# A change to a kernel

A Trainium2 kernel in raw Bass. Each change is traced through the code before it is run; then its result is given, and at the end why.

## The kernel

This version passes the check below. Parts that the changes do not touch are left out, as marked.

~~~python
from contextlib import ExitStack
import concourse.bass as bass
from concourse import mybir
F32 = mybir.dt.float32
F32R = mybir.dt.float32r
ALU = mybir.AluOpType
ACT = mybir.ActivationFunctionType
AX = mybir.AxisListType
P = 128
PATCH = 16
ALPHA = 100.0
ATTN_EPS = 1e-10
# ... lines 13 to 16 left out
class Chain:
    def __init__(self, eng, sem, turn=0, per_turn=0):
        self.eng, self.sem, self.turn, self.per_turn, self.n = eng, sem, turn, per_turn, 0
    def done(self, ins):
        ins.then_inc(self.sem, 1)
        self.n += 1
    def settle(self):
        self.eng.wait_ge(self.sem, self.turn * self.per_turn + self.n)
    def end(self):
        assert self.n == self.per_turn, (self.n, self.per_turn)
def stand(eng, idle):
    eng.sem_inc(idle, 1)
def early_fusion(nc, x, txt, tok_w, tok_b, w_qkv, w_proj, b_proj, gfc1_w, gfc1_b, gfc2_w, gfc2_b,
                 W1, b1, W2, b2, ln_g, ln_b, tv_W1, tv_b1, tv_W2, tv_b2, tv_ln_g, tv_ln_b, out):
    B, C, IMG, _ = x.shape
    HP = IMG // PATCH
    NPATCH = HP * HP
    S = NPATCH + txt.shape[1]
    SE = S + S % 2
    D = tok_w.shape[0]
    DC = D // P
    HEADS, HD = 8, 64
    E, F, _ = tv_W1.shape
    CI = C * PATCH
    HALF = HP // 2
    TILES = [(0, HALF * HP), (HALF * HP, HALF * HP), (NPATCH, S - NPATCH)]
    NT = len(TILES)
    CHUNKS = F // P
    GROUPS = B // GROUP
    TURNS = B // 2
    def scratch(name, shape, dtype=F32):
        return nc.dram_tensor(name, shape, dtype, kind="Internal").ap()
    h2_dram = scratch("h2_scratch", (B, S, D))
    x2_dram = scratch("x2_scratch", (B, P, 2, DC, SE))
    gh_dram = scratch("gh_scratch", (B, P, DC))
# ... lines 52 to 56 left out
    with ExitStack() as whole:
        in_use = []
        def sem(name):
            in_use.append(nc.alloc_semaphore(name))
            return in_use[-1]
# ... lines 62 to 65 left out
        def pair(name):
            return [sem(f"{name}{p}") for p in range(2)]
        ps = whole.enter_context(nc.psum_tensor("ps", [P, 8, 512], F32))
        ident = whole.enter_context(nc.sbuf_tensor("ident", [P, P], F32))
# ... lines 70 to 73 left out
def prepare_and_attend(env):
    (nc, sem, pair, end_phase, ps, ident, norm_gain, x, txt, tok_w, tok_b, w_qkv, w_proj, b_proj, gfc1_w, gfc1_b,
     W1, W2, ln_g, ln_b, tv_ln_g, tv_ln_b, h2_dram, x2_dram, gh_dram, w1_dram, w2_dram) = [env[k] for k in (
         "nc sem pair end_phase ps ident norm_gain x txt tok_w tok_b w_qkv w_proj b_proj gfc1_w gfc1_b "
         "W1 W2 ln_g ln_b tv_ln_g tv_ln_b h2_dram x2_dram gh_dram w1_dram w2_dram").split()]
    S, SE, D, DC, HEADS, HD, E, F, CI, HP, HALF, TILES, NT, TURNS, C, IMG = [env[k] for k in (
        "S SE D DC HEADS HD E F CI HP HALF TILES NT TURNS C IMG").split()]
    PAIRS_J = PATCH // 2
    HA = HD + 1
    with ExitStack() as scope:
        def sb(name, shape, dt=F32):
            return scope.enter_context(nc.sbuf_tensor(name, shape, dt))
        tok_wT = sb("tok_wT", [2 * CI, PAIRS_J, D])
        tok_bias = sb("tok_bias", [P, D])
        proj_bias = sb("proj_bias", [P, D])
        norm_bias = sb("norm_bias", [P, D])
        gate_bias = sb("gate_bias", [P, DC])
        ones = sb("ones", [P, P])
        wq = sb("wq", [P, 2, DC, D], F32R)
        wv = sb("wv", [P, 2, DC, D], F32R)
        wp = sb("wp", [P, 2, DC, D], F32R)
        wg = sb("wg", [P, 2, DC, D], F32R)
        with ExitStack() as inner:
            def sbi(name, shape, dt=F32):
                return inner.enter_context(nc.sbuf_tensor(name, shape, dt))
# ... lines 99 to 115 left out
            with nc.Block() as block:
# ... lines 117 to 159 left out
                def _(act):
# ... lines 161 to 163 left out
                    for n, (src, dst, k) in enumerate(pieces):
# ... lines 165 to 167 left out
                        nc.scalar.copy(base_high[:], raw_base[:]).then_inc(base_h, 1)
                        act.wait_ge(base_split, n + 1)
                        act.dma_start(flat(dst[0], k), base_high[:].bitcast(F32)).then_inc(base_out, 16)
                        act.dma_start(flat(dst[1], k), base_low[:].bitcast(F32)).then_inc(base_out, 16)
                @block.vector
                def _(dve):
# ... lines 174 to 179 left out
                    for ec in range(DC):
                        dve.tensor_copy(tok_perm[:, ec, :, :],
                                        raw_tok[:, ec, :].rearrange("p (ci j) -> p j ci", j=PATCH)).then_inc(perm_ready, 1)
                    for dc in range(DC):
                        dve.wait_ge(prep_pe, PAIRS_J + dc + 1)
                        split([wg[:, k, dc, :] for k in range(2)], ps[:, dc, :])
                    dve.wait_ge(ld_qkv, 16)
                    for dc in range(DC):
                        for kv, w in enumerate((wq, wv)):
                            cols = raw_qkv[:, dc, :].rearrange("p (d kv h) -> p kv h d", kv=2, h=HEADS)[:, kv]
# ... lines 190 to 193 left out
                    for own, loaded in ((norm_gain, ld_tvg), (norm_bias, ld_tvb)):
                        dve.wait_ge(loaded, 16)
                        for e in range(1, E):
                            mine.settle()
                            mine.done(dve.tensor_tensor(tv_norm[:, 0, :], tv_norm[:, 0, :], tv_norm[:, e, :], ALU.add))
                        mine.settle()
                        mine.done(dve.scalar_tensor_tensor(tv_norm[:, 0, :], own[:], -float(E), tv_norm[:, 0, :],
                                                           ALU.mult, ALU.add))
                        mine.settle()
                        dve.scalar_tensor_tensor(own[:], tv_norm[:, 0, :], LN_MERGE, own[:], ALU.mult,
                                                 ALU.add).then_inc(tv_used, 1)
                    for n in range(len(pieces)):
                        dve.wait_ge(base_h, n + 1)
                        dve.tensor_tensor(base_low[:], raw_base[:], base_high[:].bitcast(F32),
                                          ALU.subtract).then_inc(base_split, 1)
        end_phase()
        patches = [sb(f"patches{t}", [2 * CI, HALF, IMG]) for t in range(2)]
# ... lines 211 to 223 stand in the diff
        std = [sb(f"std{p}", [P, NT]) for p in range(2)]
        rstd = [sb(f"rstd{p}", [P, NT]) for p in range(2)]
        norm2 = [sb(f"norm2_{p}", [P, NT]) for p in range(2)]
        top = [sb(f"top{p}", [P, 1]) for p in range(2)]
        top_all = [sb(f"top_all{p}", [P, 1]) for p in range(2)]
        qsq = [sb(f"qsq{p}", [P, NT, HEADS]) for p in range(2)]
        root_a = [sb(f"root_a{p}", [P, HEADS]) for p in range(2)]
        root_b = [sb(f"root_b{p}", [P, 1]) for p in range(2)]
        inv = [sb(f"inv{p}", [P, HEADS]) for p in range(2)]
# ... lines 233 to 259 stand in the diff
                    for shift in range(2):
                        for c in range(C):
                            at = shift * CI + c * PATCH
                            sp.dma_start(patches[t][at:at + PATCH, :, 0:IMG - shift],
# ... lines 264 to 497 stand in the diff
                        mine.settle()
                        stand(dve, idle)
                        for t, (at, n) in enumerate(TILES):
# ... lines 501 to 552 stand in the diff
                        mine.done(dve.reciprocal(inv[p][:], inv[p][:]))
                        mine.settle()
                        mine.done(dve.tensor_scalar(exp_scale[p][:], inv[p][:], 2.0 * ALPHA, None, ALU.mult))
                        mine.done(dve.tensor_scalar(neg_scale[p][:], inv[p][:], -ALPHA, None, ALU.mult))
                        mine.settle()
# ... lines 558 to 605 stand in the diff
         "nc sem pair end_phase ps ident norm_gain gfc2_w gfc2_b b1 b2 tv_W1 tv_b1 tv_W2 tv_b2 out "
         "h2_dram x2_dram gh_dram w1_dram w2_dram gate_dram bias1_dram bias2_dram").split()]
    S, SE, D, DC, E, F, B, TILES, NT, CHUNKS, GROUPS = [env[k] for k in (
        "S SE D DC E F B TILES NT CHUNKS GROUPS").split()]
    MERGE_BANKS = 8
    QUARTERS = 4
    J1 = P // STRIPE // QUARTERS
    J2 = D // STRIPE // QUARTERS
    with ExitStack() as scope:
        def sb(name, shape, dt=F32):
            return scope.enter_context(nc.sbuf_tensor(name, shape, dt))
        pick1 = sb("pick1", [P, STRIPE, GROUP], F32R)
        pick2 = sb("pick2", [P, STRIPE, GROUP], F32R)
        with ExitStack() as inner:
            def sbi(name, shape, dt=F32):
                return inner.enter_context(nc.sbuf_tensor(name, shape, dt))
# ... lines 622 to 629 left out
            tokens = sbi("tokens", [1, B])
# ... lines 631 to 643 left out
            mix_ld, gh_ld, mix_dve, mix_pe, mix_out = sem("mix_ld"), sem("gh_ld"), sem("mix_dve"), sem("mix_pe"), sem("mix_out")
            reps_ready, gates_ready, mix_ready = sem("reps_ready"), sem("gates_ready"), sem("mix_ready")
            with nc.Block() as block:
                @block.sync
                def _(sp):
                    with nc.allow_non_contiguous_dma(reason="gate sums and biases, once"):
                        sp.dma_start(raw_gfc2[:], gfc2_w).then_inc(mix_ld, 16)
                        sp.dma_start(gate_row[:], gfc2_b.rearrange("(a e) -> a e", a=1)).then_inc(mix_ld, 16)
                        sp.dma_start(hidden[:], gh_dram.rearrange("b p m -> p b m")).then_inc(gh_ld, 16)
# ... lines 653 to 684 left out
                def _(dve):
# ... lines 686 to 690 left out
                    for m in range(DC):
                        cols = gfc2T[:, m, :]
# ... lines 693 to 731 left out
        gates = sb("gates", [P, 2, P])
# ... lines 733 to 1039 left out
~~~

## The check

Each version is built for the chip and then run in the instruction-level simulator with its race detector on. The run must end, and the outputs must be finite and agree with the reference within bounds. A version can fail by a data race, a semaphore race, a deadlock, NaN or inf, wrong values, a read of memory that it has not written, or a refusal by the build. The simulator fills memory that was never written with NaN and refuses most reads of bytes that still belong to an earlier tile.

## Change 1, to the kernel above

~~~diff
--- before.py
+++ after.py
@@ -211,13 +211,15 @@
         h = [sb(f"h{p}", [P, NT, D]) for p in range(2)]
         rows = [sb(f"rows{p}", [P, NT, D]) for p in range(2)]
         xT = [sb(f"xT{p}", [P, 2, DC, SE], F32R) for p in range(2)]
-        q = [sb(f"q{p}", [P, NT, HEADS, HA]) for p in range(2)]
-        v = [sb(f"v{p}", [P, NT, HEADS, HA]) for p in range(2)]
-        q_keys = sb("q_keys", [HA, HEADS, S])
-        q_queries = sb("q_queries", [HA, HEADS, SE])
+        v = [sb(f"v{p}", [P, NT, HEADS, P]) for p in range(2)]
+        q_keys = sb("q_keys", [P, HEADS, SE])
+        q_queries = sb("q_queries", [P, HEADS, SE])
+        pick_squares = sb("pick_squares", [P, 2])
         PROBS = 4
         probs = sb("probs", [P, PROBS, NT, SE])
-        squares = sb("squares", [P, D])
+        denoms = sb("denoms", [P, 2, SE])
+        inv_denoms = sb("inv_denoms", [P, 2, SE])
+        attn = sb("attn", [P, 2, SE])
         stats = [sb(f"stats{p}", [P, NT, 6]) for p in range(2)]
         moments = [sb(f"moments{p}", [P, NT, 2]) for p in range(2)]
         var_eps = [sb(f"var_eps{p}", [P, NT]) for p in range(2)]
@@ -233,27 +235,43 @@
         exp_scale = [sb(f"exp_scale{p}", [P, HEADS]) for p in range(2)]
         neg_scale = [sb(f"neg_scale{p}", [P, HEADS]) for p in range(2)]
         exp_bias = [sb(f"exp_bias{p}", [P, NT, HEADS]) for p in range(2)]
-        recip = sb("recip", [P, 2, 2, NT])
         gate_sum = [sb(f"gate_sum{p}", [P, DC]) for p in range(2)]
         patch_ld = pair("patch_ld")
         txt_ld, h_free, xT_free, h2_out, x2_out = pair("txt_ld"), pair("h_free"), pair("xT_free"), pair("h2_out"), pair("x2_out")
         init = sem("init")
-        tok_mm, x1T_mm, q_mm, v_mm, a_mm = pair("tok_mm"), pair("x1T_mm"), pair("q_mm"), pair("v_mm"), pair("a_mm")
-        qT_mm, score_mm, pv_mm, aT_mm, proj_mm = pair("qT_mm"), pair("score_mm"), pair("pv_mm"), pair("aT_mm"), pair("proj_mm")
+        tok_mm, x1T_mm, v_mm, qsq_mm, a_mm = pair("tok_mm"), pair("x1T_mm"), pair("v_mm"), pair("qsq_mm"), pair("a_mm")
+        qT_mm, score_mm, pv_mm, proj_mm = pair("qT_mm"), pair("score_mm"), pair("pv_mm"), pair("proj_mm")
         x2T_mm, gate_mm = pair("x2T_mm"), pair("gate_mm")
         var1, var2, std1, std2 = pair("var1"), pair("var2"), pair("std1"), pair("std2")
         x1_ready, x2_ready, top_ready, top_done = pair("x1_ready"), pair("x2_ready"), pair("top_ready"), pair("top_done")
         x1T_high, x1T_low, aT_high, aT_low = pair("x1T_high"), pair("x1T_low"), pair("aT_high"), pair("aT_low")
         x2T_high, x2T_low = pair("x2T_high"), pair("x2T_low")
-        q_copied, v_copied, q_ready, roots = pair("q_copied"), pair("v_copied"), pair("q_ready"), pair("roots")
+        v_copied, qsq_ready, roots = pair("v_copied"), pair("qsq_ready"), pair("roots")
         scales, keys_ready, queries_ready, exp_done = pair("scales"), pair("keys_ready"), pair("queries_ready"), pair("exp_done")
-        attn_ready, biased, h2_ready, h2_biased, gate_done = (pair("attn_ready"), pair("biased"), pair("h2_ready"),
-                                                             pair("h2_biased"), pair("gate_done"))
-        att_dve, stats_done, idle = sem("att_dve"), sem("stats_done"), sem("idle")
+        denoms_ready, divided, biased, h2_ready, h2_biased, gate_done = (
+            pair("denoms_ready"), pair("divided"), pair("biased"), pair("h2_ready"), pair("h2_biased"), pair("gate_done"))
+        first_dve, unit_dve = sem("first_dve"), pair("unit_dve")
+        stats_done, idle = sem("stats_done"), sem("idle")
         x_view = x.rearrange("b c (hp i) w -> b c i hp w", i=PATCH)
-        def bank(p, k):
-            return ps[:, 4 * p + k, :]
+        TOK_BANKS = [7, 6]
+        X1T_BANKS = [0, 1, 6]
+        QT_BANKS = [4, 5, 0, 1]
+        V_BANKS = [6, 4, 5]
+        QSQ_BANK, A_BANK = 1, 0
+        PV_BANKS = [2, 3, 4, 5]
+        PROJ_BANKS = X2T_BANKS = [7, 2, 3]
+        HP2 = HEADS // 2
+        def half(hd):
+            return slice(0, HD) if hd % 2 == 0 else slice(HD, P)
+        def other(hd):
+            return half(hd + 1)
         with nc.Block() as block:
+            def units(eng, unit):
+                with eng.Fori(0, TURNS - 1) as i:
+                    unit(i, 0, i, True, True)
+                    unit(i, 1, i + 1, True, True)
+                unit(TURNS - 1, 0, TURNS - 1, True, False)
+                unit(TURNS - 1, 1, TURNS, False, False)
             @block.sync
             def _(sp):
                 def load_patches(b, t):
@@ -264,234 +282,270 @@
                                          x_view[b, c][:, HALF * t:HALF * (t + 1), shift:IMG]).then_inc(patch_ld[t], 16)
                 def load_txt(b, p):
                     sp.dma_start(h[p][0:TILES[2][1], 2, :], txt[b]).then_inc(txt_ld[p], 16)
+                def unit(i, p, j, has_next, has_second):
+                    if has_second:
+                        for t in range(2):
+                            sp.wait_ge(tok_mm[1 - p], 2 * j + t + 1)
+                            stand(sp, idle)
+                            load_patches(2 * i + 2 + p, t)
+                    sp.wait_ge(h2_biased[p], NT * i + NT)
+                    for t, (at, n) in enumerate(TILES):
+                        sp.dma_start(h2_dram[2 * i + p, at:at + n, :], h[p][0:n, t, :]).then_inc(h2_out[p], 16)
+                    sp.wait_ge(h2_out[p], 16 * NT * i + 16 * NT)
+                    sp.sem_inc(h_free[p], 1)
+                    if has_second:
+                        load_txt(2 * i + 2 + p, p)
+                    sp.wait_ge(x2T_low[p], NT * i + NT)
+                    sp.wait_ge(gate_done[p], DC * i + 2 * DC)
+                    stand(sp, idle)
+                    sp.dma_start(x2_dram[2 * i + p], xT[p][:].bitcast(F32)).then_inc(x2_out[p], 16)
+                    sp.dma_start(gh_dram[2 * i + p], gate_sum[p][:]).then_inc(x2_out[p], 16)
+                    sp.wait_ge(x2_out[p], 32 * i + 32)
+                    sp.sem_inc(xT_free[p], 1)
                 for p in range(2):
                     sp.sem_inc(h_free[p], 1)
                     sp.sem_inc(xT_free[p], 1)
                     load_txt(p, p)
                 for t in range(2):
                     load_patches(0, t)
-                def turn(i, last=False):
-                    for t in range(2):
-                        sp.wait_ge(tok_mm[0], 2 * i + t + 1)
-                        load_patches(2 * i + 1, t)
-                    if not last:
-                        for t in range(2):
-                            sp.wait_ge(tok_mm[1], 2 * i + t + 1)
-                            load_patches(2 * i + 2, t)
-                    for p in range(2):
-                        sp.wait_ge(h2_biased[p], NT * i + NT)
-                        for t, (at, n) in enumerate(TILES):
-                            sp.dma_start(h2_dram[2 * i + p, at:at + n, :], h[p][0:n, t, :]).then_inc(h2_out[p], 16)
-                        sp.wait_ge(x2T_low[p], NT * i + NT)
-                        sp.wait_ge(gate_done[p], DC * i + 2 * DC)
-                        sp.dma_start(x2_dram[2 * i + p], xT[p][:].bitcast(F32)).then_inc(x2_out[p], 16)
-                        sp.dma_start(gh_dram[2 * i + p], gate_sum[p][:]).then_inc(x2_out[p], 16)
-                        sp.wait_ge(h2_out[p], 16 * NT * i + 16 * NT)
-                        sp.sem_inc(h_free[p], 1)
-                        if not last:
-                            load_txt(2 * i + 2 + p, p)
-                        sp.wait_ge(x2_out[p], 32 * i + 32)
-                        sp.sem_inc(xT_free[p], 1)
-                with sp.Fori(0, TURNS - 1) as i:
-                    turn(i)
-                turn(TURNS - 1, last=True)
+                for t in range(2):
+                    sp.wait_ge(tok_mm[0], t + 1)
+                    load_patches(1, t)
+                units(sp, unit)
             @block.gpsimd
             def _(pool):
+                def begin(i, p):
+                    pool.wait_ge(top_ready[p], i + 1)
+                    stand(pool, idle)
+                    nc.gpsimd.partition_all_reduce(top_all[p][:], top[p][:], P,
+                                                   bass.bass_isa.ReduceOp.max).then_inc(top_done[p], 1)
+                    pool.wait_ge(x1_ready[p], NT * i + NT)
+                    for t, (at, n) in enumerate(TILES):
+                        nc.gpsimd.tensor_tensor(h[p][0:n, t, :], h[p][0:n, t, :], proj_bias[0:n, :],
+                                                ALU.add).then_inc(biased[p], 1)
+                def unit(i, p, j, has_next, has_second):
+                    pool.wait_ge(x2_ready[p], NT * i + NT)
+                    for t, (at, n) in enumerate(TILES):
+                        nc.gpsimd.tensor_tensor(h[p][0:n, t, :], h[p][0:n, t, :], norm_bias[0:n, :],
+                                                ALU.add).then_inc(h2_biased[p], 1)
+                    if has_second:
+                        begin(i + 1, p)
                 for p in range(2):
                     nc.gpsimd.memset(v[p][:], 1.0).then_inc(init, 1)
-                with pool.Fori(0, TURNS) as i:
-                    for p in range(2):
-                        pool.wait_ge(top_ready[p], i + 1)
-                        stand(pool, idle)
-                        nc.gpsimd.partition_all_reduce(top_all[p][:], top[p][:], P,
-                                                       bass.bass_isa.ReduceOp.max).then_inc(top_done[p], 1)
-                        pool.wait_ge(x1_ready[p], NT * i + NT)
-                        for t, (at, n) in enumerate(TILES):
-                            nc.gpsimd.tensor_tensor(h[p][0:n, t, :], h[p][0:n, t, :], proj_bias[0:n, :],
-                                                    ALU.add).then_inc(biased[p], 1)
-                    for p in range(2):
-                        pool.wait_ge(x2_ready[p], NT * i + NT)
-                        for t, (at, n) in enumerate(TILES):
-                            nc.gpsimd.tensor_tensor(h[p][0:n, t, :], h[p][0:n, t, :], norm_bias[0:n, :],
-                                                    ALU.add).then_inc(h2_biased[p], 1)
+                begin(0, 0)
+                begin(0, 1)
+                units(pool, unit)
             @block.tensor
             def _(pe):
-                def three_passes(dst, w, w_at, xT_p, cols, tokens_out):
-                    n = 0
-                    for wk, xk in ((0, 0), (1, 0), (0, 1)):
+                PARTS = ((0, 0), (1, 0), (0, 1))
+                def rows_out(dst, w, p, cols):
+                    for n, (wk, xk) in enumerate(PARTS):
                         for dc in range(DC):
-                            moving, still = w[:, wk, dc, w_at], xT_p[:, xk, dc, cols]
-                            if not tokens_out:
-                                moving, still = still, moving
-                            m = pe.matmul(dst, still, moving, start=(n == 0), stop=(n == 3 * DC - 1))
-                            n += 1
+                            m = pe.matmul(dst, xT[p][:, xk, dc, cols], w[:, wk, dc, :],
+                                          start=(n + dc == 0), stop=(n == 2 and dc == DC - 1))
                     return m
-                def turn_rows(i, p, ready, signal):
+                def columns_out(dst, w, p, chunk):
+                    for n, (wk, xk) in enumerate(PARTS):
+                        for dc in range(DC):
+                            m = pe.matmul(dst, w[:, wk, dc, chunk * P:(chunk + 1) * P], xT[p][:, xk, dc, :],
+                                          start=(n + dc == 0), stop=(n == 2 and dc == DC - 1))
+                    return m
+                def turn_rows(i, p, ready, signal, banks):
                     for t, (at, n) in enumerate(TILES):
-                        pe.wait_ge(ready[p], ready_per(ready) * i + (t + 1 if ready is not attn_ready else 2 * HEADS // 2))
+                        pe.wait_ge(ready[p], NT * i + t + 1)
                         for dc in range(DC):
-                            m = pe.transpose(bank(p, t)[:, dc * n:(dc + 1) * n], rows[p][0:n, t, dc * P:(dc + 1) * P],
+                            m = pe.transpose(ps[:, banks[t], dc * n:(dc + 1) * n], rows[p][0:n, t, dc * P:(dc + 1) * P],
                                              ident[0:n, 0:n])
                         m.then_inc(signal[p], 1)
-                def ready_per(ready):
-                    return HEADS if ready is attn_ready else NT
-                def tokens(i, p):
-                    pe.wait_ge(gate_done[p], DC * i + DC)
+                def tokens(i, p, before=None, between=None):
                     for t in range(2):
+                        if t and between is not None:
+                            sums_of_squares(*between)
+                        if before is not None:
+                            if t == 0:
+                                pe.wait_ge(x2T_low[p], NT * before[0] + 1)
+                            else:
+                                pe.wait_ge(v_copied[1 - p], NT * before[1] + 1)
                         pe.wait_ge(patch_ld[t], 2 * C * 16 * (2 * i + p + 1))
+                        if t and before is None and p:
+                            pe.wait_ge(v_copied[0], 1)
                         for jj in range(PAIRS_J):
-                            m = pe.matmul(bank(p, t)[0:TILES[t][1], :], patches[t][:, :, 2 * jj:IMG:PATCH],
+                            m = pe.matmul(ps[0:TILES[t][1], TOK_BANKS[t], :], patches[t][:, :, 2 * jj:IMG:PATCH],
                                           tok_wT[:, jj, :], start=(jj == 0), stop=(jj == PAIRS_J - 1))
                         m.then_inc(tok_mm[p], 1)
-                def queries_values(i, p):
+                def queries(i, p):
                     pe.wait_ge(x1T_low[p], NT * i + NT)
-                    for t, (at, n) in enumerate(TILES):
-                        three_passes(bank(p, t)[0:n, :], wq, slice(None), xT[p], slice(at, at + n), True)\
-                            .then_inc(q_mm[p], 1)
+                    for k in range(HP2):
+                        columns_out(ps[:, QT_BANKS[k], 0:SE], wq, p, k).then_inc(qT_mm[p], 1)
+                def values(i, p):
                     for t, (at, n) in enumerate(TILES):
                         if t:
-                            pe.wait_ge(q_copied[p], NT * i + t)
-                        three_passes(bank(p, (3 + t) % 4)[0:n, :], wv, slice(None), xT[p], slice(at, at + n), True)\
-                            .then_inc(v_mm[p], 1)
-                QT_BANKS = [0, 1, 3, 2]
-                def turn_queries(i, p):
-                    pe.wait_ge(q_ready[p], NT * i + NT)
+                            pe.wait_ge(queries_ready[p], 4 * HP2 * i + 4 * t)
+                        rows_out(ps[0:n, V_BANKS[t], :], wv, p, slice(at, at + n)).then_inc(v_mm[p], 1)
+                def squares(i, p):
+                    pe.wait_ge(queries_ready[p], 4 * HP2 * i + 4 * HP2)
                     for t, (at, n) in enumerate(TILES):
-                        m = pe.matmul(bank(p, 2)[:, 0:HEADS], ones[0:n, :], qsq[p][0:n, t, :], start=(t == 0), stop=(t == NT - 1))
+                        for hd in range(HEADS):
+                            m = pe.matmul(ps[0:n, QSQ_BANK, t * HEADS + hd:t * HEADS + hd + 1], q_queries[:, hd, at:at + n],
+                                          pick_squares[:, hd % 2:hd % 2 + 1], start=True, stop=True)
+                    m.then_inc(qsq_mm[p], 1)
+                def sums_of_squares(i, p):
+                    pe.wait_ge(qsq_ready[p], NT * i + NT)
+                    for t, (at, n) in enumerate(TILES):
+                        m = pe.matmul(ps[:, A_BANK, 0:HEADS], ones[0:n, :], qsq[p][0:n, t, :], start=(t == 0), stop=(t == NT - 1))
                     m.then_inc(a_mm[p], 1)
+                def attend(i, p):
+                    pe.wait_ge(keys_ready[p], HEADS * i + HEADS)
+                    pe.wait_ge(gate_done[1 - p], DC * i + DC * (1 + p))
                     pe.wait_ge(v_copied[p], NT * i + NT)
-                    for hd in range(HEADS):
-                        if hd == 3:
-                            pe.wait_ge(roots[p], 2 * i + 2)
-                        if hd >= 4:
-                            pe.wait_ge(queries_ready[p], HEADS * i + hd - 3)
-                        for t, (at, n) in enumerate(TILES):
-                            m = pe.transpose(bank(p, QT_BANKS[hd % 4])[0:HA, at:at + n], q[p][0:n, t, hd, :], ident[0:n, 0:n])
-                        m.then_inc(qT_mm[p], 1)
-                def attend(i, p):
-                    pe.wait_ge(queries_ready[p], HEADS * i + HEADS)
-                    pe.wait_ge(keys_ready[p], HEADS * i + HEADS)
                     def scores(hd):
                         for s, (at, n) in enumerate(TILES):
                             k = NT * hd + s
                             if k >= 2:
                                 pe.wait_ge(exp_done[p], NT * HEADS * i + k - 1)
-                            pe.matmul(bank(p, k % 2)[0:n, 0:SE], q_keys[:, hd, at:at + n], q_queries[:, hd, :],
+                            pe.matmul(ps[0:n, k % 2, 0:SE], q_keys[:, hd, at:at + n], q_queries[:, hd, :],
                                       start=True, stop=True).then_inc(score_mm[p], 1)
-                    def values(hd):
+                    def weighted(hd):
                         pe.wait_ge(exp_done[p], NT * HEADS * i + NT * hd + NT)
-                        if hd % 2 == 0 and hd >= 4:
-                            pe.wait_ge(attn_ready[p], HEADS * i + hd - 2)
-                        o = bank(p, 2 + hd // 2 % 2)[:, 0:2 * NT * HA].rearrange("p (k t d) -> p k t d", k=2, t=NT)
-                        for t, (at, n) in enumerate(TILES):
-                            for s, (sat, sn) in enumerate(TILES):
-                                m = pe.matmul(o[0:n, hd % 2, t, :], probs[0:sn, hd % PROBS, s, at:at + n],
-                                              v[p][0:sn, s, hd, :], start=(s == 0), stop=(s == NT - 1))
-                        if hd % 2:
-                            m.then_inc(pv_mm[p], 1)
-                    for hd in range(HEADS + 1):
-                        if hd < HEADS:
-                            scores(hd)
-                        if hd:
-                            values(hd - 1)
+                        if hd >= 4:
+                            pe.wait_ge(divided[p], HEADS * i + hd - 3)
+                        for s, (at, n) in enumerate(TILES):
+                            m = pe.matmul(ps[:, PV_BANKS[hd % 4], 0:SE], v[p][0:n, s, hd, :], probs[0:n, hd % PROBS, s, :],
+                                          start=(s == 0), stop=(s == NT - 1))
+                        m.then_inc(pv_mm[p], 1)
+                    scores(0)
+                    for hd in range(HEADS):
+                        if hd + 1 < HEADS:
+                            scores(hd + 1)
+                        weighted(hd)
                 def project(i, p):
-                    pe.wait_ge(aT_low[p], NT * i + NT)
+                    pe.wait_ge(aT_low[p], HP2 * i + HP2)
                     for t, (at, n) in enumerate(TILES):
-                        three_passes(bank(p, t)[0:n, :], wp, slice(None), xT[p], slice(at, at + n), True)\
-                            .then_inc(proj_mm[p], 1)
-                def gates(i, p):
+                        rows_out(ps[0:n, PROJ_BANKS[t], :], wp, p, slice(at, at + n)).then_inc(proj_mm[p], 1)
+                def gates(i, p, j=None):
                     pe.wait_ge(x2T_low[p], NT * i + NT)
+                    if j is not None:
+                        pe.wait_ge(roots[1 - p], 2 * j + 2)
                     for m in range(DC):
-                        three_passes(bank(p, m)[:, 0:SE], wg, slice(m * P, (m + 1) * P), xT[p], slice(0, SE), False)\
-                            .then_inc(gate_mm[p], 1)
+                        columns_out(ps[:, m, 0:SE], wg, p, m).then_inc(gate_mm[p], 1)
+                def unit(i, p, j, has_next, has_second):
+                    o = 1 - p
+                    attend(i, p)
+                    if has_next:
+                        turn_rows(j, o, x1_ready, x1T_mm, X1T_BANKS)
+                    project(i, p)
+                    if has_next:
+                        queries(j, o)
+                    turn_rows(i, p, x2_ready, x2T_mm, X2T_BANKS)
+                    if has_next:
+                        values(j, o)
+                        squares(j, o)
+                    if has_second:
+                        tokens(i + 1, p, before=(i, j), between=(j, o))
+                    elif has_next:
+                        sums_of_squares(j, o)
+                    gates(i, p, j if has_next else None)
                 pe.wait_ge(init, 4)
-                with pe.Fori(0, TURNS) as i:
-                    for p in range(2):
-                        tokens(i, p)
-                    for p in range(2):
-                        turn_rows(i, p, x1_ready, x1T_mm)
-                        queries_values(i, p)
-                    for p in range(2):
-                        turn_queries(i, p)
-                        attend(i, p)
-                    for p in range(2):
-                        turn_rows(i, p, attn_ready, aT_mm)
-                        project(i, p)
-                    for p in range(2):
-                        turn_rows(i, p, x2_ready, x2T_mm)
-                        gates(i, p)
+                tokens(0, 0)
+                turn_rows(0, 0, x1_ready, x1T_mm, X1T_BANKS)
+                queries(0, 0)
+                values(0, 0)
+                squares(0, 0)
+                tokens(0, 1, between=(0, 0))
+                pe.wait_ge(roots[0], 2)
+                units(pe, unit)
             @block.scalar
             def _(act):
                 def root_of_variance(i, p, var, std_sem):
                     act.wait_ge(var[p], i + 1)
                     nc.scalar.activation(std[p][:], var_eps[p][:], ACT.Sqrt).then_inc(std_sem[p], 1)
-                def high_part(i, p, mm, signal):
+                def high_part(i, p, mm, signal, banks):
                     for t, (at, n) in enumerate(TILES):
                         act.wait_ge(mm[p], NT * i + t + 1)
                         nc.scalar.copy(xT[p][:, 0, :, at:at + n],
-                                       bank(p, t)[:, 0:DC * n].rearrange("p (c n) -> p c n", c=DC)).then_inc(signal[p], 1)
-                def copy_q(i, p):
-                    for t, (at, n) in enumerate(TILES):
-                        act.wait_ge(q_mm[p], NT * i + t + 1)
-                        nc.scalar.copy(q[p][0:n, t, :, 0:HD],
-                                       bank(p, t)[0:n, :].rearrange("p (h d) -> p h d", h=HEADS)).then_inc(q_copied[p], 1)
-                def queries(i, p):
+                                       ps[:, banks[t], 0:DC * n].rearrange("p (c n) -> p c n", c=DC)).then_inc(signal[p], 1)
+                def turned_queries(i, p, pairs):
+                    for k in pairs:
+                        act.wait_ge(qT_mm[p], HP2 * i + k + 1)
+                        for hd in (2 * k, 2 * k + 1):
+                            src = ps[half(hd), QT_BANKS[k], 0:SE]
+                            nc.scalar.copy(q_queries[half(hd), hd, :], src).then_inc(queries_ready[p], 1)
+                            nc.scalar.activation(q_queries[other(hd), hd, :], src, ACT.Square).then_inc(queries_ready[p], 1)
+                def softmax_roots(i, p):
                     act.wait_ge(a_mm[p], i + 1)
-                    nc.scalar.activation(root_a[p][:], bank(p, 2)[:, 0:HEADS], ACT.Sqrt).then_inc(roots[p], 1)
+                    nc.scalar.activation(root_a[p][:], ps[:, A_BANK, 0:HEADS], ACT.Sqrt).then_inc(roots[p], 1)
                     act.wait_ge(top_done[p], i + 1)
                     nc.scalar.activation(root_b[p][:], top_all[p][:], ACT.Sqrt, scale=float(D)).then_inc(roots[p], 1)
-                    for hd in range(HEADS):
-                        act.wait_ge(qT_mm[p], HEADS * i + hd + 1)
-                        nc.scalar.copy(q_queries[:, hd, 0:S], bank(p, [0, 1, 3, 2][hd % 4])[0:HA, 0:S])\
-                            .then_inc(queries_ready[p], 1)
-                def exponentials(i, p):
+                def attend(i, p):
                     act.wait_ge(scales[p], NT * i + NT)
+                    def copy_denominators(k):
+                        for hd in (2 * k, 2 * k + 1):
+                            act.wait_ge(pv_mm[p], HEADS * i + hd + 1)
+                            nc.scalar.copy(denoms[half(hd), k % 2, :], ps[other(hd), PV_BANKS[hd % 4], 0:SE])\
+                                .then_inc(denoms_ready[p], 1)
+                    def high_of_pair(k):
+                        act.wait_ge(divided[p], HEADS * i + 2 * k + 2)
+                        nc.scalar.copy(xT[p][:, 0, k, 0:S], attn[:, k % 2, 0:S]).then_inc(aT_high[p], 1)
                     for hd in range(HEADS):
                         if hd >= PROBS:
-                            act.wait_ge(pv_mm[p], HEADS // 2 * i + (hd - PROBS) // 2 + 1)
+                            act.wait_ge(pv_mm[p], HEADS * i + hd - PROBS + 1)
                         for s, (at, n) in enumerate(TILES):
                             k = NT * hd + s
                             act.wait_ge(score_mm[p], NT * HEADS * i + k + 1)
-                            nc.scalar.activation(probs[0:n, hd % PROBS, s, 0:S], bank(p, k % 2)[0:n, 0:S], ACT.Exp,
+                            nc.scalar.activation(probs[0:n, hd % PROBS, s, :], ps[0:n, k % 2, 0:SE], ACT.Exp,
                                                  bias=exp_bias[p][0:n, s, hd:hd + 1],
                                                  scale=exp_scale[p][0:n, hd:hd + 1]).then_inc(exp_done[p], 1)
+                        if hd >= 3 and hd % 2 == 1:
+                            copy_denominators((hd - 3) // 2)
+                        if hd >= 4 and hd % 2 == 0:
+                            high_of_pair((hd - 4) // 2)
+                    high_of_pair(HP2 - 2)
+                    copy_denominators(HP2 - 1)
+                    high_of_pair(HP2 - 1)
                 def gate_sums(i, p):
                     for m in range(DC):
                         act.wait_ge(gate_mm[p], DC * i + m + 1)
-                        nc.scalar.activation(bank(p, m)[:, 0:S], bank(p, m)[:, 0:S], ACT.Relu, bias=gate_bias[:, m:m + 1],
+                        nc.scalar.activation(ps[:, m, 0:S], ps[:, m, 0:S], ACT.Relu, bias=gate_bias[:, m:m + 1],
                                              accum_out=gate_sum[p][:, m:m + 1]).then_inc(gate_done[p], 1)
+                def unit(i, p, j, has_next, has_second):
+                    o = 1 - p
+                    attend(i, p)
+                    if has_next:
+                        act.wait_ge(xT_free[o], j + 1)
+                        high_part(j, o, x1T_mm, x1T_high, X1T_BANKS)
+                        turned_queries(j, o, range(0, 2))
+                    root_of_variance(i, p, var2, std2)
+                    if has_next:
+                        turned_queries(j, o, range(2, HP2))
+                    high_part(i, p, x2T_mm, x2T_high, X2T_BANKS)
+                    if has_next:
+                        softmax_roots(j, o)
+                    if has_second:
+                        root_of_variance(i + 1, p, var1, std1)
+                    gate_sums(i, p)
                 for p in range(2):
                     act.sem_inc(gate_done[p], DC)
-                with act.Fori(0, TURNS) as i:
-                    for p in range(2):
-                        root_of_variance(i, p, var1, std1)
-                    for p in range(2):
-                        act.wait_ge(xT_free[p], i + 1)
-                        high_part(i, p, x1T_mm, x1T_high)
-                        copy_q(i, p)
-                    for p in range(2):
-                        queries(i, p)
-                        exponentials(i, p)
-                    for p in range(2):
-                        high_part(i, p, aT_mm, aT_high)
-                    for p in range(2):
-                        root_of_variance(i, p, var2, std2)
-                    for p in range(2):
-                        high_part(i, p, x2T_mm, x2T_high)
-                        gate_sums(i, p)
+                root_of_variance(0, 0, var1, std1)
+                act.wait_ge(xT_free[0], 1)
+                high_part(0, 0, x1T_mm, x1T_high, X1T_BANKS)
+                turned_queries(0, 0, range(HP2))
+                softmax_roots(0, 0)
+                root_of_variance(0, 1, var1, std1)
+                units(act, unit)
             @block.vector
             def _(dve):
                 for p in range(2):
                     dve.memset(moments[p][:], 0.0).then_inc(stats_done, 1)
                     dve.memset(qsq[p][:], 0.0).then_inc(stats_done, 1)
                     dve.memset(xT[p][:, :, :, S:SE].bitcast(F32), 0.0).then_inc(stats_done, 1)
-                dve.memset(q_queries[:, :, S:SE], 0.0).then_inc(stats_done, 1)
-                dve.memset(q_keys[HD:HA, :, :], 1.0).then_inc(init, 1)
-                dve.wait_ge(stats_done, 7)
+                dve.memset(pick_squares[0:HD, 0:1], 0.0).then_inc(stats_done, 1)
+                dve.memset(pick_squares[0:HD, 1:2], 1.0).then_inc(stats_done, 1)
+                dve.memset(pick_squares[HD:P, 0:1], 1.0).then_inc(stats_done, 1)
+                dve.memset(pick_squares[HD:P, 1:2], 0.0).then_inc(stats_done, 1)
+                dve.memset(q_keys[:], -0.5).then_inc(init, 1)
+                dve.wait_ge(stats_done, 10)
                 dve.engine_nop().then_inc(init, 1)
-                PER_TURN = 78
-                with dve.Fori(0, TURNS) as i:
-                    mine = Chain(dve, att_dve, i, PER_TURN)
+                def own(mine):
                     def statistics(p, var):
                         for t, (at, n) in enumerate(TILES):
                             mine.done(dve.bn_stats(stats[p][0:n, t, :], h[p][0:n, t, :]))
@@ -501,52 +555,52 @@
                             mine.done(dve.bn_aggr(moments[p][0:n, t, :], stats[p][0:n, t, :]))
                         mine.settle()
                         dve.tensor_scalar(var_eps[p][:], moments[p][:, :, 1], LN_EPS, None, ALU.add).then_inc(var[p], 1)
-                    def normalise(p, std_sem, ready):
+                    def normalise(i, p, std_sem, ready):
                         dve.wait_ge(std_sem[p], i + 1)
                         mine.done(dve.reciprocal(rstd[p][:], std[p][:]))
                         mine.settle()
                         for t, (at, n) in enumerate(TILES):
                             dve.tensor_scalar(rows[p][0:n, t, :], h[p][0:n, t, :], moments[p][0:n, t, 0:1],
                                               rstd[p][0:n, t:t + 1], ALU.subtract, ALU.mult).then_inc(ready[p], 1)
-                    def token_statistics(p):
+                    def token_statistics(i, p):
                         dve.wait_ge(h_free[p], i + 1)
                         for t in range(2):
                             n = TILES[t][1]
                             dve.wait_ge(tok_mm[p], 2 * i + t + 1)
-                            mine.done(dve.tensor_tensor(h[p][0:n, t, :], bank(p, t)[0:n, :], tok_bias[0:n, :], ALU.add))
+                            mine.done(dve.tensor_tensor(h[p][0:n, t, :], ps[0:n, TOK_BANKS[t], :], tok_bias[0:n, :], ALU.add))
                         dve.wait_ge(txt_ld[p], 16 * i + 16)
                         mine.settle()
                         statistics(p, var1)
-                    def first_norm(p):
-                        normalise(p, std1, x1_ready)
+                    def first_norm(i, p):
+                        normalise(i, p, std1, x1_ready)
                         mine.done(dve.tensor_tensor(norm2[p][:], rstd[p][:], rstd[p][:], ALU.mult))
                         mine.settle()
                         mine.done(dve.tensor_tensor(norm2[p][:], norm2[p][:], moments[p][:, :, 1], ALU.mult))
                         mine.settle()
                         dve.tensor_reduce(top[p][:], norm2[p][:], AX.X, ALU.max).then_inc(top_ready[p], 1)
-                    def low_part(p, high, low):
+                    def low_part(i, p, high, low, banks):
                         for t, (at, n) in enumerate(TILES):
                             dve.wait_ge(high[p], NT * i + t + 1)
                             dve.tensor_tensor(xT[p][:, 1, :, at:at + n],
-                                              bank(p, t)[:, 0:DC * n].rearrange("p (c n) -> p c n", c=DC),
+                                              ps[:, banks[t], 0:DC * n].rearrange("p (c n) -> p c n", c=DC),
                                               xT[p][:, 0, :, at:at + n].bitcast(F32), ALU.subtract).then_inc(low[p], 1)
-                    def copy_v_square_q(p):
-                        for t, (at, n) in enumerate(TILES):
-                            dve.wait_ge(q_copied[p], NT * i + t + 1)
-                            qt = q[p][0:n, t, :, 0:HD]
-                            sq = squares[0:n, :].rearrange("p (h d) -> p h d", h=HEADS)
-                            mine.done(dve.tensor_tensor(sq, qt, qt, ALU.mult))
-                            mine.settle()
-                            mine.done(dve.tensor_reduce(qsq[p][0:n, t, :], sq, AX.X, ALU.add))
-                            mine.settle()
-                            dve.tensor_scalar(q[p][0:n, t, :, HD], qsq[p][0:n, t, :], -0.5, None,
-                                              ALU.mult).then_inc(q_ready[p], 1)
+                    def keys(i, p, pairs):
+                        for hd in range(2 * pairs[0], 2 * pairs[-1] + 2):
+                            dve.wait_ge(queries_ready[p], 2 * HEADS * i + 2 * hd + 1)
+                            dve.tensor_copy(q_keys[half(hd), hd, :], q_queries[half(hd), hd, :]).then_inc(keys_ready[p], 1)
+                    def copy_values(i, p):
                         for t, (at, n) in enumerate(TILES):
                             dve.wait_ge(v_mm[p], NT * i + t + 1)
-                            dve.tensor_copy(v[p][0:n, t, :, 0:HD],
-                                            bank(p, (3 + t) % 4)[0:n, :].rearrange("p (h d) -> p h d", h=HEADS))\
-                                .then_inc(v_copied[p], 1)
-                    def softmax_scales(p):
+                            src = ps[0:n, V_BANKS[t], :].rearrange("p (k e d) -> p k e d", e=2, d=HD)
+                            dst = v[p][0:n, t, :, :].rearrange("p (k e) (f d) -> p k e f d", e=2, f=2)
+                            mine.done(dve.tensor_copy(dst[:, :, 0, 0, :], src[:, :, 0, :]))
+                            dve.tensor_copy(dst[:, :, 1, 1, :], src[:, :, 1, :]).then_inc(v_copied[p], 1)
+                    def copy_squares(i, p):
+                        dve.wait_ge(qsq_mm[p], i + 1)
+                        for t, (at, n) in enumerate(TILES):
+                            dve.tensor_copy(qsq[p][0:n, t, :], ps[0:n, QSQ_BANK, t * HEADS:(t + 1) * HEADS])\
+                                .then_inc(qsq_ready[p], 1)
+                    def softmax_scales(i, p):
                         dve.wait_ge(roots[p], 2 * i + 2)
                         mine.done(dve.tensor_scalar(inv[p][:], root_a[p][:], root_b[p][:, 0:1], ATTN_EPS, ALU.mult, ALU.add))
                         mine.settle()
@@ -558,48 +612,67 @@
                         for t in range(NT):
                             dve.tensor_tensor(exp_bias[p][:, t, :], qsq[p][:, t, :], neg_scale[p][:],
                                               ALU.mult).then_inc(scales[p], 1)
-                    def keys(p):
-                        for hd in range(HEADS):
-                            dve.wait_ge(queries_ready[p], HEADS * i + hd + 1)
-                            dve.tensor_copy(q_keys[0:HD, hd, :], q_queries[0:HD, hd, 0:S])\
-                                .then_inc(keys_ready[p], 1)
-                    def divide(p):
-                        for k in range(HEADS // 2):
-                            dve.wait_ge(pv_mm[p], HEADS // 2 * i + k + 1)
-                            o = bank(p, 2 + k % 2)[:, 0:2 * NT * HA].rearrange("p (k t d) -> p k t d", k=2, t=NT)
-                            for n, t0, t1 in ((TILES[0][1], 0, 2), (TILES[2][1], 2, 3)):
-                                mine.done(dve.reciprocal(recip[0:n, k % 2, :, t0:t1], o[0:n, :, t0:t1, HD]))
+                    def divide(i, p):
+                        def low_of_pair(k):
+                            dve.wait_ge(aT_high[p], HP2 * i + k + 1)
+                            dve.tensor_tensor(xT[p][:, 1, k, 0:S], attn[:, k % 2, 0:S], xT[p][:, 0, k, 0:S].bitcast(F32),
+                                              ALU.subtract).then_inc(aT_low[p], 1)
+                        for k in range(HP2):
+                            dve.wait_ge(denoms_ready[p], HEADS * i + 2 * k + 2)
+                            mine.done(dve.reciprocal(inv_denoms[:, k % 2, :], denoms[:, k % 2, :]))
                             mine.settle()
-                            for n, t0, t1 in ((TILES[0][1], 0, 2), (TILES[2][1], 2, 3)):
-                                a = rows[p][0:n, t0:t1, 2 * k * HD:(2 * k + 2) * HD].rearrange("p t (k d) -> p k t d", k=2)
-                                r = recip[0:n, k % 2, :, t0:t1].unsqueeze(3).to_broadcast([n, 2, t1 - t0, HD])
-                                dve.tensor_tensor(a, o[0:n, :, t0:t1, 0:HD], r, ALU.mult).then_inc(attn_ready[p], 1)
-                    def residual(p):
+                            for hd in (2 * k, 2 * k + 1):
+                                dve.tensor_tensor(attn[half(hd), k % 2, :], ps[half(hd), PV_BANKS[hd % 4], 0:SE],
+                                                  inv_denoms[half(hd), k % 2, :], ALU.mult).then_inc(divided[p], 1)
+                            if k:
+                                low_of_pair(k - 1)
+                        low_of_pair(HP2 - 1)
+                    def residual(i, p):
                         dve.wait_ge(biased[p], NT * i + NT)
                         for t, (at, n) in enumerate(TILES):
                             dve.wait_ge(proj_mm[p], NT * i + t + 1)
-                            mine.done(dve.tensor_tensor(h[p][0:n, t, :], bank(p, t)[0:n, :], h[p][0:n, t, :], ALU.add))
+                            mine.done(dve.tensor_tensor(h[p][0:n, t, :], ps[0:n, PROJ_BANKS[t], :], h[p][0:n, t, :], ALU.add))
                         mine.settle()
                         statistics(p, var2)
-                    for p in range(2):
-                        token_statistics(p)
-                    for p in range(2):
-                        first_norm(p)
-                    for p in range(2):
-                        low_part(p, x1T_high, x1T_low)
-                        copy_v_square_q(p)
-                    for p in range(2):
-                        keys_of = keys(p)
-                        softmax_scales(p)
-                        divide(p)
-                    for p in range(2):
-                        low_part(p, aT_high, aT_low)
-                        residual(p)
-                    for p in range(2):
-                        normalise(p, std2, x2_ready)
-                    for p in range(2):
-                        low_part(p, x2T_high, x2T_low)
-                    mine.end()
+                    return (token_statistics, first_norm, low_part, keys, copy_values, copy_squares, softmax_scales,
+                            divide, residual, normalise)
+                first = Chain(dve, first_dve, 0, 0)
+                (token_statistics, first_norm, low_part, keys, copy_values, copy_squares, softmax_scales, divide,
+                 residual, normalise) = own(first)
+                token_statistics(0, 0)
+                first_norm(0, 0)
+                low_part(0, 0, x1T_high, x1T_low, X1T_BANKS)
+                keys(0, 0, range(HP2))
+                copy_values(0, 0)
+                copy_squares(0, 0)
+                softmax_scales(0, 0)
+                token_statistics(0, 1)
+                first_norm(0, 1)
+                def unit(i, p, j, has_next, has_second):
+                    o = 1 - p
+                    mine = Chain(dve, unit_dve[p], i, DVE_PER_UNIT)
+                    (token_statistics, first_norm, low_part, keys, copy_values, copy_squares, softmax_scales, divide,
+                     residual, normalise) = own(mine)
+                    divide(i, p)
+                    if has_next:
+                        low_part(j, o, x1T_high, x1T_low, X1T_BANKS)
+                    residual(i, p)
+                    if has_next:
+                        keys(j, o, range(0, 2))
+                    normalise(i, p, std2, x2_ready)
+                    if has_next:
+                        keys(j, o, range(2, HP2))
+                    low_part(i, p, x2T_high, x2T_low, X2T_BANKS)
+                    if has_next:
+                        copy_values(j, o)
+                        copy_squares(j, o)
+                        softmax_scales(j, o)
+                    if has_second:
+                        token_statistics(i + 1, p)
+                        first_norm(i + 1, p)
+                        mine.end()
+                units(dve, unit)
+DVE_PER_UNIT = 32
 def mix_and_feed_forward(env):
     (nc, sem, pair, end_phase, ps, ident, norm_gain, gfc2_w, gfc2_b, b1, b2, tv_W1, tv_b1, tv_W2, tv_b2, out,
      h2_dram, x2_dram, gh_dram, w1_dram, w2_dram, gate_dram, bias1_dram, bias2_dram) = [env[k] for k in (
~~~

### Trace

1. Hunks in diff order.
- Buffers: `q`, `squares`, `recip` go; `v` widens to `[P, NT, HEADS, P]`; `q_keys`/`q_queries` become `[P, HEADS, SE]`; `pick_squares`, `denoms`, `inv_denoms`, `attn` are new.
- Semaphores: `q_mm`, `aT_mm`, `q_copied`, `q_ready`, `attn_ready`, `att_dve` go; `qsq_mm`, `qsq_ready`, `denoms_ready`, `divided`, `first_dve`, `unit_dve` come.
- Banks: `bank(p, k)` is replaced by shared lists (TOK 7,6; X1T 0,1,6; QT 4,5,0,1; V 6,4,5; QSQ 1; A 0; PV 2-5; PROJ/X2T 7,2,3).
- `units` staggers samples: unit (i,p) attends one sample while preparing sample (j, 1-p).
- All five engine bodies are rewritten, with `DVE_PER_UNIT = 32`.

2. Space. Per partition, `v` grows by 3·8·63·4 = 6048 B per buffer, but both `q` buffers (6240 B each) leave. The three new `[P, 2, SE]` buffers cost 24·SE B and `squares` returns 2048 B. For SE near 274 that is about 4 KiB net. `S` depends on `txt.shape[1]`, and prior slack is not printed, so no total can be formed.

3. Chain count. `assert self.n == self.per_turn` runs in units with `has_second`. The old 78 is 39 per sample: 2+3+6+4+8+3+1 = 27, so two `statistics` calls make 12, six each. New: divide 4, residual 3+6, normalise 1, copy_values 3, softmax_scales 4, token_statistics 2+6, first_norm 1+2. The sum is 32. The shorter last units skip `end` and start from 32·(TURNS-1), which is right.

4. Start-up. `stats_done` receives 6 + 4 = 10, matching `dve.wait_ge(stats_done, 10)`. `init` receives two from Pool, one from the `q_keys` memset and one from the nop: 4. The removed pad memset of `q_queries` is replaced by full-width copies; `xT` columns S:SE stay zeroed, so the query matmul writes all SE columns. No unwritten byte is read there.

5. Layout. `columns_out(..., wq, p, k)` puts heads 2k and 2k+1 on partitions 0-63 and 64-127. ACT copies q to `half(hd)` and its square to `other(hd)`. `q_keys` holds q in `half(hd)` and -0.5 elsewhere, so a score is q·k - 0.5|q|². `pick_squares` column 0 is 1 on rows 64-127 (even heads' squares), column 1 on rows 0-63. In `v`, `dst[:, :, 0, 0, :]` and `dst[:, :, 1, 1, :]` place values in the matching half and ones in the other, so denominators land in `other(hd)`. `attn[half(hd), k % 2]` is then feature chunk k. The algebra holds. The two-input divide takes one PSUM and one SBUF operand, so it has a single PSUM input.

6. Squares in one bank: 24 single-column matmuls with `start=True`. Does a later start spoil earlier columns? By the Trainium skill's PSUM page it clears bits over the bank, not data, and nothing accumulates here. Closed.

7. Banks through a middle unit (i,p), o = 1-p.
- Scores, banks 0,1: `gate_done[1 - p] >= DC*i + DC*(1+p)`. For i=1,p=0 this is 8 = initial 4 + unit (0,1)'s 4; for p=1 it is 12 = 4 + two turns. Both match.
- PV banks 2-5: gates done frees 2,3; `v_copied` at NT*i+NT frees 4,5.
- X1T 0,1,6: `weighted(7)` waited for exp count 24; bank 6 held tokens of (j,o), read before `x1_ready`.
- PROJ 7,2,3 follows `aT_low` = 4, which follows all eight divisions.
- QT 4,5,0,1: the same wait frees 4,5, and `x1T_low` frees 0,1.
- X2T follows `x2_ready`, later than the residual reads.
- V bank 6 is free by `x1T_low`; banks 4 and 5 wait `queries_ready` 16i+4 and 16i+8, four increments per pair.
- QSQ bank 1 waits 16i+16; A bank 0 is free by it too.
- Tokens: bank 7 waits `x2T_low`, bank 6 waits `v_copied` tile 0.
- Gates 0-3 wait all `x2T_low`, `roots` for bank 0, and had `qsq_ready` for bank 1.

8. Does `v_copied` cover the first of two copies per tile? The first only increments `unit_dve`. The skill calls VectorE's queue strict FIFO, and its DRAIN text says the next op does not start until the pipe empties, but also warns that this is not a data-visibility fence for a same-engine read-after-write. For data in `v`, `softmax_scales` settles the chain before the `scales` increments, ACT waits `scales`, and PE waits `exp_done`: ordered by semaphore. For bank 6, token matmuls rely on the first copy having read before the second completes. That is a read followed by an in-order op, so the FIFO order with a drained pipe covers it; this is the thinnest edge.

9. The attention loop, by hand. At hd=3 ACT runs `copy_denominators(0)`, needing `pv_mm` 2; PE issues `weighted(1)` after `scores(2)`, already consumed. At hd=4 `high_of_pair(0)` needs `divided` 2; DVE gives it after denoms 2. At hd=5 denoms 4 need pv 4; `weighted(3)` follows `scores(4)`. DVE's `low_of_pair(0)` needs the hd=4 high. At hd=7 denoms of pair 2 reuse slot 0 after ACT waited `divided` 4. The tail runs high 2, denoms 3, high 3; PE's `weighted(7)` needs `divided` 4. No cycle. `attn` slot 0 is rewritten at k=2 only after `aT_high` 1 and the earlier low, which `mine.settle()` after the k=2 reciprocal covers.

10. Could the stagger deadlock? ACT's gate sums follow `root_of_variance(i + 1, p, var1)`, which needs the next text in `h[p]`. SP now issues `load_txt` after `h2_out` and before waiting `gate_done`, so this closes. Patches for 2i+2+p wait `tok_mm[1 - p]` from the prior unit. ACT's `xT_free[o] >= j+1` is posted by SP's prior unit, whose gates precede on ACT. `softmax_roots` needs `a_mm`, issued between the token tiles; it depends on `qsq_ready`, which DVE reaches after `v_mm`. Pool's `begin(j, o)` was issued in the previous unit or before the loop, so `top_done` and `biased` arrive.

11. Last units. (TURNS-1,0) has a next but no second: PE runs `sums_of_squares`, then gates. (TURNS-1,1) has neither: gates take banks whose exps were waited. The highest patch index is 2(TURNS-2)+3 = B-1.

12. Shared single buffers. `q_queries` for (j,o) is rewritten after `qT_mm`, behind every score of (i,p) in PE order; `q_keys` follows `queries_ready`. `qsq` reaches `exp_bias` through `qsq_ready`, `a_mm`, `roots`. `rows[p]` is rewritten for x1 after `x2T_low`, hence after its transposes. `xT[o]` waits `xT_free`. All ordered.

13. Weighing. No failing line was found. The riskiest new access is the token write into bank 6 after `v_copied`, closed by VectorE's in-order queue; unprinted SBUF slack is the other risk. The forecast is a pass.

Verdict before the run: it passes the check (chance of passing: 75 in 100).

### Result

The version passed the check.

## Why change 1 passed

A near version failed with a data race:

~~~text
PsumBankConflict: PSUM bank conflict (core 0): PE WRITE(ps) and the earlier Activation READ(ps) both use PSUM bank 0, partitions 0-31, and nothing orders them: the earlier instruction is Activation instruction #53 and engine PE is only synchronized with Activation instructions through #52.
Prior Instruction I-2223 : ACT Activation wait:S[a_mm0]>=1 out=[dt.float32@root_a0_set:[[8, 128], [1, 8]]] in=[dt.float32@ps_set:[[4096, 128], [1, 8]], 0, 1, 0] func=ActivationFunctionType.Sqrt  update:S[roots0]++1
[cut]
~~~

From that version to this one:

~~~diff
--- before.py
+++ after.py
@@ -453,4 +453,5 @@
                 squares(0, 0)
                 tokens(0, 1, between=(0, 0))
+                pe.wait_ge(roots[0], 2)
                 units(pe, unit)
             @block.scalar
~~~

The easiest place to break is PSUM bank 0 at the hand-over from start-up to the first unit. With `QSQ_BANK, A_BANK = 1, 0`, ACT's `softmax_roots(0, 0)` reads bank 0 into `root_a`, and PE's first score (`k % 2` is 0) writes it.

None of `attend(0, 0)`'s own waits covers that read. `keys_ready` and `v_copied` come from DVE, which posts them before it waits `roots`. `gate_done[1]` must reach DC, a value `act.sem_inc(gate_done[p], DC)` posts before the read. The `exp_done` wait starts only at `k >= 2`.

The near version lacks `pe.wait_ge(roots[0], 2)`. Its message names a PE write against the Activation Sqrt that waits for `a_mm0`, reads `ps`, writes `root_a0` and updates `roots0`, on bank 0. The added wait takes both Sqrt increments, so that read is finished before `units(pe, unit)`.

Inside the units, `pe.wait_ge(roots[1 - p], 2 * j + 2)` in `gates` does the same for each later sample, before the next attention. The rule comes from the message and the Trainium skill's PSUM page: two engines may not use one bank and quadrant unordered, a read against a write included.

The trace in hindsight. Step 7 came closest: it lists `roots` as the guard of bank 0 before the gates, and its count of 8 for i=1, p=0 and 12 for p=1 recounts. It followed a middle unit only. For the first unit the `gate_done` value is preloaded, so the order rests on `pe.wait_ge(roots[0], 2)`, which no step quotes; step 13 chose bank 6 as the riskiest write instead. The pass was reached without closing the place where the near version fails. The result settles step 2's open space total for the build, and the simulator accepts the bank 6 order of step 8; the chip is not run. Step 3's 32 and step 4's 10 and 4 recount.

To carry over. When a loop is software-pipelined over shared PSUM banks, trace the first unit after the prologue separately: a semaphore preloaded for the first trip orders none of the prologue's reads, so check for each such bank that another wait covers those reads.
